# A change to a kernel

A Trainium2 kernel in raw Bass. Each change is traced through the code before it is run; then its result is given, and at the end why.

## The inputs

From the reference program:

~~~python
kernel_name = 'mk_dlrm_tower_d1_rec_r8_55f27a'
~~~

The reference program's inputs, by name, type and shape:

~~~text
r_dense_proj: float32 [2048, 128]
ids: int32 [2048, 26]
tbl_0: float32 [1000, 128]
tbl_1: float32 [1000, 128]
tbl_2: float32 [12500, 128]
tbl_3: float32 [1000, 128]
tbl_4: float32 [1250, 128]
tbl_5: float32 [125000, 128]
tbl_6: float32 [1250, 128]
tbl_7: float32 [12500, 128]
tbl_8: float32 [1000, 128]
tbl_9: float32 [1250, 128]
tbl_10: float32 [12500, 128]
tbl_11: float32 [1000, 128]
tbl_12: float32 [12500, 128]
tbl_13: float32 [1000, 128]
tbl_14: float32 [1250, 128]
tbl_15: float32 [1000, 128]
tbl_16: float32 [1250, 128]
tbl_17: float32 [12500, 128]
tbl_18: float32 [1000, 128]
tbl_19: float32 [12500, 128]
tbl_20: float32 [1000, 128]
tbl_21: float32 [1250, 128]
tbl_22: float32 [12500, 128]
tbl_23: float32 [1250, 128]
tbl_24: float32 [1000, 128]
tbl_25: float32 [1000, 128]
W_top1: float32 [607, 512]
b_top1: float32 [512]
W_top2: float32 [512, 256]
b_top2: float32 [256]
W_top3: float32 [256, 1]
~~~

## The kernel

This version passes the check below. Lines that stand in the diff are not repeated here, as marked.

~~~python
from contextlib import ExitStack
import numpy as np
import concourse.bass as bass
from concourse import mybir
F32 = mybir.dt.float32
F32R = mybir.dt.float32r
I32 = mybir.dt.int32
ACT = mybir.ActivationFunctionType
ALU = mybir.AluOpType
P = 128
D = 128
TABLES = 26
VECS = TABLES + 1
LOOKUPS = 10
LOOK_ROWS = 1000
LOOK_K = 125
LOOK_CH = LOOK_ROWS // LOOK_K
UNIT_CH = LOOK_CH // 2
LOAD_K = LOOK_K // 16 * 16
RAWS = 4
SLOTS = 5
HALF_UNITS = LOOKUPS // 2
GATHERS = TABLES - LOOKUPS
ROWS = 1 + GATHERS
ROW = 28
HALF = ROW // 2
FOLD = HALF - 1
QUAD = 32
PAIRS = VECS * (VECS - 1) // 2
# ... lines 30 to 38 stand in the diff
def pair_rows(fields):
    vector = [0] + [1 + f for f in fields]
    rows = []
    for i in range(FOLD):
        for p in range(VECS):
            a, b = (p, i + HALF) if p < i + HALF else (i, p - FOLD)
            a, b = sorted((vector[a], vector[b]))
            rows.append(a * VECS - a * (a + 1) // 2 + b - a - 1)
    return np.array(rows)
def build(nc, dense, ids, look_ids, tables, look_tables, w1_dense, w1_pairs, b1, w2, b2, w3,
          fold_mask, identity, row_numbers, out):
# ... lines 50 to 56 stand in the diff
            return ctx.enter_context(nc.sbuf_tensor(name, shape, dt))
        def psum(name, shape):
            return ctx.enter_context(nc.psum_tensor(name, shape, F32))
        def sem(name):
# ... lines 61 to 67 stand in the diff
        assert LOOKUPS % 2 == 0 and LOOKUPS % SLOTS == 0
        STEP_IDS = LOOKUPS // 2
        step_ids = [sb(f"step_ids{a}", [P, STEP_IDS, PAIR], I32) for a in range(2)]
        onehot = sb("onehot", [LOOK_K, SLOTS, UNIT_CH, PAIR], F32R)
        looked = sb("looked", [D, LOOKUPS, PAIR])
        row_no = sb("row_no", [P, LOOK_CH])
        gram_rows = sb("gram_rows", [P, 2, FOLD, QUAD])
        pair_rows_sb = sb("pair_rows_sb", [P, PAIRS])
        block_ip = pair_rows_sb[:, :].rearrange("p (i m) -> p i m", i=FOLD)
        dense_new = sb("dense_new", [D, PAIR])
        dense_T = sb("dense_T", [D, PAIR])
        pairs_T = sb("pairs_T", [P, CHUNKS, PAIR])
        h1_T = raw[3][:, 0:H1 // P * PAIR].rearrange("p (c b) -> p c b", c=H1 // P)
        h2_T = raw[0][:, 0:H2 // P * PAIR].rearrange("p (c b) -> p c b", c=H2 // P)
        y_col = raw[1][:, 0:2]
        w1_sb = sb("w1_sb", [P, 1 + CHUNKS, H1])
        w2_sb = sb("w2_sb", [P, H1 // P, H2])
        b2_sb = sb("b2_sb", [P, H2 // P])
        w3_sb = sb("w3_sb", [P, H2 // P])
        ident = sb("ident", [P, P])
        mask = sb("mask", [P, FOLD, FOLD], I32)
        look_odd = psum("look_odd", [D, 512])
        vec_act = [psum(f"vec_act{j}", [P, GROUP, P]) for j in range(2)]
        gram = psum("gram", [P, QUAD, QUAD])
# ... lines 92 to 108 stand in the diff
        ids_in = sem("ids_in")
        dense_in = [sem(f"dense_in{j}") for j in range(2)]
        gathered = [[sem(f"gathered{j}_{h}") for h in range(2)] for j in range(2)]
        step_ids_in = [sem(f"step_ids_in{a}") for a in range(2)]
# ... lines 113 to 124 stand in the diff
        pairs_ready, pairs_copied = sem("pairs_ready"), sem("pairs_copied")
        h1_ready, h1_copied = sem("h1_ready"), sem("h1_copied")
        h2_ready, h2_copied = sem("h2_ready"), sem("h2_copied")
        y_ready, y_copied, y_out = sem("y_ready"), sem("y_copied"), sem("y_out")
        def at(n):
            return bass.ds(n * P, P)
        def positive(n):
# ... lines 132 to 138 stand in the diff
            @block.sync
# ... lines 140 to 146 stand in the diff
                        sp.wait_ge(onehot_made, LOOKUPS * (s - 1))
                    first = a * LOOKUPS // 2
                    src = look_ids[first:first + STEP_IDS, bass.ds(pair * PAIR, PAIR)]
                    sp.dma_start(step_ids[a][:, :, :],
                                 src.unsqueeze(0).broadcast_to([P, STEP_IDS, PAIR])).then_inc(step_ids_in[a], 16)
                def load_table(f):
                    if f >= RAWS:
                        sp.wait_ge(table_split, f - RAWS + 1)
                    src = look_tables[f].rearrange("(p c) d -> p c d", c=LOOK_CH)
                    for rows in (slice(0, LOAD_K), slice(LOAD_K, LOOK_K)):
                        sp.dma_start(raw_table(f)[rows], src[rows]).then_inc(table_in[f], 16)
                def load_weight(dst, src):
                    sp.dma_start(dst, src).then_inc(weights_in, 16)
                sp.dma_start(ids_sb[:, :, :], ids).then_inc(ids_in, 16)
                sp.dma_start(row_no[:, :], row_numbers).then_inc(row_no_in, 16)
                load_step(0, 0, 0)
                load_table(0)
                sp.dma_start(ident[:, :], identity).then_inc(ident_in, 16)
                load_table(1)
                load_dense(0, 0)
                load_table(2)
                load_step(1, 1, 0)
                load_dense(1, 1)
                load_table(3)
                for f in range(4, LOOKUPS):
                    load_table(f)
                load_step(2, 0, 1)
                sp.dma_start(mask[:, :, :].rearrange("p i q -> p (i q)"), fold_mask).then_inc(mask_in, 16)
                load_weight(b2_sb[:, :], b2)
                load_weight(w3_sb[:, :], w3)
                load_weight(w1_sb[0:CHUNK, 1:3, :], w1_pairs[0:2 * CHUNK, :].rearrange("(c k) n -> k c n", k=CHUNK))
                load_weight(w1_sb[0:CHUNK, 3, :], w1_pairs[2 * CHUNK:3 * CHUNK, :])
                load_weight(w1_sb[CHUNK:CHUNK + 1, 3, :], b1)
                load_weight(w2_sb[:, :, :], w2.rearrange("(c k) n -> k c n", k=P))
                sp.wait_ge(table_split, LOOKUPS - RAWS + 1)
                sp.dma_start(w1_dense_raw, w1_dense.rearrange("(c k) n -> k c n", k=D)).then_inc(w1_dense_in, 16)
                load_step(3, 1, 1)
                load_dense(2, 0)
                load_dense(3, 1)
                with sp.Fori(2, pairs) as r:
                    load_step(2 * r, 0, r)
                    load_step(2 * r + 1, 1, r)
                    load_dense(2 * r, 0)
                    load_dense(2 * r + 1, 1)
                sp.wait_ge(y_out, 16 * (pairs + 1))
            @block.gpsimd
            def _(pool):
                def gather(t):
                    j = t % 2
                    if t >= 2:
                        pool.wait_ge(turned, GROUPS * (t - 1))
                        if t >= 3:
                            pool.wait_ge(gram_half1, t - 2)
                        pool.sem_inc(gather_begun, 1)
                    for k in range(GATHERS):
                        if k == HALF_GATHERS and t >= 2:
                            pool.wait_ge(gram_half0, t - 1)
                            pool.sem_inc(gather_begun, 1)
                        nc.gpsimd.indirect_dma_start(
                            out=vecs[j][:, 1 + k, :], out_offset=None, in_=tables[k],
                            in_offset=bass.IndirectOffsetOnAxis(ap=ids_sb[:, t, k:k + 1], axis=0),
                        ).then_inc(gathered[j][k // HALF_GATHERS], 16)
                pool.wait_ge(ids_in, 16)
                for t in range(tiles):
                    gather(t)
            @block.tensor
            def _(pe):
                def turn_group(t, j, q):
# ... lines 215 to 227 stand in the diff
                    for q in range(HALF_GROUPS) if half == 0 else range(HALF_GROUPS, GROUPS):
# ... lines 229 to 242 stand in the diff
                                         start=ch == 0, stop=False)
                        last = nc.tensor.matmul(bank, look_lo[:, f, ch, :], onehot[:, i % SLOTS, c, :],
                                                start=False, stop=ch == LOOK_CH - 1)
                    last.then_inc(onehot_used, 1)
                def pairs_out(t, bank=pairs_ps):
                    pe.wait_ge(folded, t + 1)
                    if positive(t):
                        pe.wait_ge(pairs_copied, t)
                    for c in range(CHUNKS):
                        last = nc.tensor.transpose(
                            bank[0:CHUNK, c, :],
                            pair_rows_sb[:, c * CHUNK:(c + 1) * CHUNK], ident[:, :])
                    last.then_inc(pairs_ready, 1)
                def layer1_operands(o):
                    cols = slice(o * P, (o + 1) * P)
                    operands = [(w1_sb[:, 0, cols], dense_T[:, :])]
                    for c in range(CHUNKS):
                        k = CHUNK + (c == CHUNKS - 1)
                        operands.append((w1_sb[0:k, 1 + c, cols], pairs_T[0:k, c, :]))
# ... lines 262 to 297 stand in the diff
                    for g in range(GRAM_PARTS[part], GRAM_PARTS[part + 1]):
                        for s in range(P // QUAD):
                            v = vecs_T[j][:, s * QUAD + g, :]
                            last = nc.tensor.matmul(
# ... lines 302 to 357 stand in the diff
                for i in range(LOOKUPS):
                    look_up(1, 1, 0, i)
                tile(0, 0, 0, first=True, mlp=False)
                tile(1, 1, 0, mlp=False)
                pe.wait_ge(w1d_summed, 1)
                pe.wait_ge(weights_in, 6 * 16)
                with pe.Fori(1, pairs - 1) as r:
# ... lines 365 to 389 stand in the diff
                        end = nc.tensor.matmul(hid1_end[o], *end_ops[o][c], start=False, stop=c == CHUNKS)
                    end.then_inc(h1_ready, 1)
                pe.wait_ge(y_copied, pairs - 1)
                for c, o in ((0, 0), (0, 1), (1, 0), (1, 1), (2, 0), (3, 0), (2, 1), (3, 1)):
                    if o == 0:
                        pe.wait_ge(h1_copied, 2 * (pairs - 1) + c + 1)
                    end = nc.tensor.matmul(hid2_end[o], *layer2_operand(o, c), start=c == 0, stop=c == H1 // P - 1)
                    if c == H1 // P - 1:
                        end.then_inc(h2_ready, 1)
# ... lines 399 to 410 stand in the diff
                    dve.wait_ge(gram_ready, t + 1)
                    nc.vector.transpose(gram_rows[:, :, :, :].rearrange("p h n m -> p (h n m)"),
                                        gram[:, :, 0:2 * FOLD].rearrange("p g n -> p n g")).then_inc(gram_turned, 1)
                    dve.wait_ge(gram_turned, t + 1)
                    if positive(t):
                        dve.wait_ge(pairs_ready, t)
                    nc.vector.tensor_copy(block_ip, gram_rows[:, 1, :, 0:VECS]).then_inc(half_copied, 1)
                    dve.wait_ge(half_copied, t + 1)
                    dve.sem_inc(fold_begun, 1)
                    nc.vector.copy_predicated(block_ip[:, :, HALF:VECS], mask[:, :, :],
                                              gram_rows[:, 0, :, 1:HALF]).then_inc(folded, 1)
                def make_unit(s, a, i, f, half):
                    if positive(LOOKUPS * s + i + 1 - SLOTS):
                        dve.wait_ge(onehot_used, LOOKUPS * s + i + 1 - SLOTS)
                    for c in range(UNIT_CH):
                        ch = half * UNIT_CH + c
                        last = nc.vector.tensor_scalar(
                            onehot[:, i % SLOTS, c, :], step_ids[a][0:LOOK_K, f - a * LOOKUPS // 2, :],
                            row_no[0:LOOK_K, ch:ch + 1], None, ALU.is_equal)
                    last.then_inc(onehot_made, 1)
                def take_low(f):
                    dve.wait_ge(table_high, f + 1)
                    nc.vector.tensor_tensor(look_lo[:, f, :, :], raw_table(f), look_hi[:, f, :, :].bitcast(F32),
                                            ALU.subtract).then_inc(table_split, 1)
                def tile(t, j, pair, first=False, look=True):
                    made = units(j)
                    def unit(i):
                        if look:
                            make_unit(t + 2, j, *made[i])
                    if look:
                        dve.wait_ge(step_ids_in[j], 16 * (pair + 2))
                    for i in range(HALF_UNITS):
                        unit(i)
                    if not first:
                        turn(t - 1)
                    for i in range(HALF_UNITS, LOOKUPS):
                        unit(i)
                nc.vector.memset(gram[:, 0:16, :], 0.0).then_inc(dve_set, 1)
                nc.vector.memset(gram[:, 16:32, :], 0.0).then_inc(dve_set, 1)
                nc.vector.memset(pairs_T[96:P, CHUNKS - 1, :], 1.0).then_inc(dve_set, 1)
                dve.wait_ge(row_no_in, 16)
                for s in range(2):
                    dve.wait_ge(step_ids_in[s], 16)
                    for i, f, half in units(s):
                        make_unit(s, s, i, f, half)
                        if half == 1:
                            take_low(f)
                tile(0, 0, 0, first=True)
                dve.wait_ge(mask_in, 16)
                tile(1, 1, 0)
                dve.wait_ge(w1_dense_in, 16)
                nc.vector.tensor_tensor(w1_sb[:, 0, :], w1_dense_raw[:, 0, :], w1_dense_raw[:, 1, :],
                                        ALU.add).then_inc(w1d_summed, 1)
                with dve.Fori(1, pairs - 1) as r:
                    tile(2 * r, 0, r)
                    tile(2 * r + 1, 1, r)
                last = tiles - 1
                turn(last - 2)
                turn(last - 1)
                def turn_half(h):
                    return nc.vector.transpose(gram_rows[:, h, :, :].rearrange("p n m -> p (n m)"),
                                               gram[:, :, h * FOLD:(h + 1) * FOLD].rearrange("p g n -> p n g"))
                dve.wait_ge(gram_ready, tiles)
                dve.wait_ge(folded, last)
                turn_half(1).then_inc(half_turned, 1)
                turn_half(0).then_inc(gram_turned, 1)
                dve.wait_ge(gram_turned, tiles)
                dve.wait_ge(half_copied, tiles)
                dve.sem_inc(fold_begun, 1)
                nc.vector.copy_predicated(block_ip[:, :, HALF:VECS], mask[:, :, :],
# ... lines 481 to 494 stand in the diff
                def copy_pairs(t, j, bank=pairs_ps):
                    act.wait_ge(pairs_ready, t + 1)
                    nc.scalar.copy(pairs_T[0:CHUNK, :, j * P:(j + 1) * P], bank[0:CHUNK, :, :]).then_inc(pairs_copied, 1)
                def relu1(m, half):
                    act.wait_ge(h1_ready, 2 * m + half + 1)
                    nc.scalar.activation(h1_T[:, 2 * half:2 * half + 2, :], hid1[:, :, :], ACT.Relu).then_inc(h1_copied, 1)
                def relu2(m):
                    act.wait_ge(h2_ready, m + 1)
                    nc.scalar.activation(h2_T[:, 0, :], hid2[:, 0, :], ACT.Relu, bias=b2_sb[:, 0:1])
                    nc.scalar.activation(h2_T[:, 1, :], hid2[:, 1, :], ACT.Relu,
                                         bias=b2_sb[:, 1:2]).then_inc(h2_copied, 1)
                def result(m, bank=y_ps):
                    act.wait_ge(y_ready, m + 1)
                    act.wait_ge(y_out, 16 * (m + 1))
                    nc.scalar.copy(y_col, bank).then_inc(y_copied, 1)
                    act.wait_ge(y_copied, m + 1)
# ... lines 511 to 554 stand in the diff
                act.sem_inc(y_out, 16)
                ahead = LOOKUPS // 2
                for k in range(ahead):
                    take_high(k)
                for s in range(2):
# ... lines 560 to 569 stand in the diff
                tile(0, 0, 0, first=True, mlp=False)
                act.wait_ge(dve_set, 3)
                act.wait_ge(weights_in, 6 * 16)
                tile(1, 1, 0, mlp=False)
                with act.Fori(1, pairs - 1) as r:
# ... lines 575 to 604 stand in the diff
    nc = bacc.Bacc("TRN2", target_bir_lowering=False, num_devices=1)
    w1 = np.asarray(inputs["W_top1"])
    dense = np.ascontiguousarray(inputs["r_dense_proj"])
    ids = np.asarray(inputs["ids"])
    small = [f for f in range(TABLES) if inputs[f"tbl_{f}"].shape[0] == LOOK_ROWS][:LOOKUPS]
    large = [f for f in range(TABLES) if f not in small]
    arrays = {
        "dense": dense,
        "ids": np.ascontiguousarray(ids[:, large].reshape(-1, P, GATHERS).transpose(1, 0, 2)),
        "look_ids": np.ascontiguousarray(ids[:, small].T),
        "w1_dense": np.ascontiguousarray(np.concatenate([w1[0:D], w1[D + PAIRS:]], axis=0)),
        "w1_pairs": np.ascontiguousarray(w1[D:D + PAIRS][pair_rows(large + small)]),
        "b1": np.ascontiguousarray(np.asarray(inputs["b_top1"]).reshape(1, H1)),
        "w2": np.ascontiguousarray(inputs["W_top2"]),
        "b2": np.ascontiguousarray(np.asarray(inputs["b_top2"]).reshape(H2 // P, P).T),
        "w3": np.ascontiguousarray(np.asarray(inputs["W_top3"]).reshape(H2 // P, P).T),
        "fold_mask": np.ascontiguousarray(np.broadcast_to(
            np.triu(np.ones((FOLD, FOLD), np.int32)).reshape(1, -1), (P, FOLD * FOLD))),
        "identity": np.eye(P, dtype=np.float32),
        "row_numbers": np.arange(P * LOOK_CH, dtype=np.float32).reshape(P, LOOK_CH),
    }
    for f in range(TABLES):
        arrays[f"tbl_{f}"] = np.ascontiguousarray(inputs[f"tbl_{f}"])
    ap = {name: nc.dram_tensor(name, a.shape, mybir.dt.from_np(a.dtype), kind="ExternalInput").ap()
          for name, a in arrays.items()}
    out = nc.dram_tensor("y", (P, dense.shape[0] // P), F32, kind="ExternalOutput").ap()
    build(nc, ap["dense"], ap["ids"], ap["look_ids"], [ap[f"tbl_{f}"] for f in large],
          [ap[f"tbl_{f}"] for f in small], ap["w1_dense"], ap["w1_pairs"], ap["b1"], ap["w2"], ap["b2"],
          ap["w3"], ap["fold_mask"], ap["identity"], ap["row_numbers"], out)
    r = run_bass_kernel_spmd(nc, [arrays], core_ids=[0])
    return np.ascontiguousarray(r.results[0]["y"].T).reshape(dense.shape[0], 1)
~~~

## The check

Each version is built for the chip and then run in the instruction-level simulator with its race detector on. The run must end, and the outputs must be finite and agree with the reference within bounds. A version can fail by a data race, a semaphore race, a deadlock, NaN or inf, wrong values, a read of memory that it has not written, or a refusal by the build. The simulator fills memory that was never written with NaN and refuses most reads of bytes that still belong to an earlier tile.

## Change 1, to the kernel above

~~~diff
--- before.py
+++ after.py
@@ -30,9 +30,13 @@
 CHUNKS = 3
 CHUNK = PAIRS // CHUNKS
 GROUP = 4
-GROUPS = -(-ROWS // GROUP)
+GROUPS = GATHERS // GROUP
 HALF_GATHERS = GATHERS // 2
 HALF_GROUPS = HALF_GATHERS // GROUP
+DUOS = LOOKUPS // 2
+DUO_BANK = (2, 0, 1, 0, 1)
+DUO_BACK = (5, 3, 3, 2, 2)
+EARLY = 4
 PARTS = 4
 GRAM_PARTS = tuple(QUAD * n // PARTS for n in range(PARTS + 1))
 H1, H2 = 512, 256
@@ -50,7 +54,7 @@
     batch = dense.shape[0]
     tiles = batch // P
     pairs = tiles // 2
-    assert tiles % 2 == 0 and pairs >= 3 and len(tables) == GATHERS and GROUPS == 5
+    assert tiles % 2 == 0 and pairs >= 3 and len(tables) == GATHERS and GROUPS == 4
     PAIR = 2 * P
     with ExitStack() as ctx:
         def sb(name, shape, dt=F32):
@@ -61,7 +65,8 @@
             return ctx.enter_context(nc.semaphore(name))
         ids_sb = sb("ids_sb", [P, tiles, GATHERS], I32)
         vecs = [sb(f"vecs{j}", [P, ROWS, D]) for j in range(2)]
-        vecs_T = [sb(f"vecs_T{j}", [D, P, ROW]) for j in range(2)]
+        vecs_both = sb("vecs_T", [D, 2, P, ROW])
+        vecs_T = [vecs_both[:, j, :, :] for j in range(2)]
         raw = [sb(f"raw{k}", [P, LOOK_CH * D]) for k in range(RAWS)]
         look_hi = sb("look_hi", [LOOK_K, LOOKUPS, LOOK_CH, D], F32R)
         look_lo = sb("look_lo", [LOOK_K, LOOKUPS, LOOK_CH, D], F32R)
@@ -92,17 +97,18 @@
         small = psum("small", [P, 512])
         hid1 = psum("hid1", [P, 2, PAIR])
         look_bank = psum("look_ps", [D, 512])
-        look_ps = [look_bank[:, 0:PAIR], look_odd[:, 0:PAIR]]
+        hid1_bank = hid1[:, :, :].rearrange("p o b -> p (o b)")
+        look_ps = [look_bank[:, :], look_odd[:, :], hid1_bank]
         pairs_ps = small[:, 0:CHUNKS * P].rearrange("p (c b) -> p c b", c=CHUNKS)
-        hid2 = small[:, :].rearrange("p (c b) -> p c b", c=H2 // P)
+        dense_ps = small[:, CHUNKS * P:(CHUNKS + 1) * P]
+        hid2 = hid1
         y_ps = small[:, 0:2]
-        hid1_bank = hid1[:, :, :].rearrange("p o b -> p (o b)")
-        pairs_end = [bank[:, 0:CHUNKS * P].rearrange("p (c b) -> p c b", c=CHUNKS) for bank in (look_bank, hid1_bank)]
+        pairs_end = look_bank[:, 0:CHUNKS * P].rearrange("p (c b) -> p c b", c=CHUNKS)
         gram_banks = gram[:, :, :].rearrange("p g n -> p (g n)")
         vec_banks = [bank[:, :, :].rearrange("p v b -> p (v b)") for bank in vec_act]
         hid1_end = [look_bank[:, 0:PAIR], gram_banks[:, 0:PAIR], gram_banks[:, 512:512 + PAIR], vec_banks[0][:, 0:PAIR]]
         hid2_end = [small[:, 0:PAIR], vec_banks[1][:, 0:PAIR]]
-        y_end = look_odd[:, 0:2]
+        y_ends = [hid1[:, 0, 0:2], look_odd[:, 0:2]]
         def raw_table(f):
             return raw[f % RAWS][0:LOOK_K, :].rearrange("p (c d) -> p c d", c=LOOK_CH)
         w1_dense_raw = raw[LOOKUPS % RAWS][:, 0:2 * H1].rearrange("p (c n) -> p c n", c=2)
@@ -113,12 +119,14 @@
         table_in = [sem(f"table_in{n}") for n in range(LOOKUPS)]
         table_high, table_split = sem("table_high"), sem("table_split")
         w1_dense_in = sem("w1_dense_in")
-        onehot_made, onehot_used, looked_up, merged = sem("onehot_made"), sem("onehot_used"), sem("looked_up"), sem("merged")
+        onehot_made, onehot_used, looked_up = sem("onehot_made"), sem("onehot_used"), sem("looked_up")
+        early_merged, late_merged = sem("early_merged"), sem("late_merged")
         gather_begun, fold_begun = sem("gather_begun"), sem("fold_begun")
         gram_half0, gram_half1 = sem("gram_half0"), sem("gram_half1")
         ident_in, weights_in, mask_in, row_no_in = sem("ident_in"), sem("weights_in"), sem("mask_in"), sem("row_no_in")
         dve_set, w1d_summed = sem("dve_set"), sem("w1d_summed")
         turned, copied = sem("turned"), sem("copied")
+        dense_turned, dense_placed = sem("dense_turned"), sem("dense_placed")
         dense_copied, dense_moved = sem("dense_copied"), sem("dense_moved")
         gram_ready, gram_turned = sem("gram_ready"), sem("gram_turned")
         half_turned, half_copied, folded = sem("half_turned"), sem("half_copied"), sem("folded")
@@ -132,7 +140,7 @@
             return not isinstance(n, int) or n > 0
         FIRST_TURN, SECOND_TURN = 4, 8
         def q_bank(j, q):
-            return (j * GROUPS + q) % 2
+            return q % 2
         def units(a):
             return [(i, (a * LOOKUPS + i) // 2, (a * LOOKUPS + i) % 2) for i in range(LOOKUPS)]
         with nc.Block() as block:
@@ -140,7 +148,7 @@
             def _(sp):
                 def load_dense(t, j):
                     if positive(t - 1):
-                        sp.wait_ge(turned, GROUPS * (t - 1))
+                        sp.wait_ge(dense_turned, t - 1)
                     sp.dma_start(vecs[j][:, 0, :], dense[at(t), :]).then_inc(dense_in[j], 16)
                 def load_step(s, a, pair):
                     if positive(s - 1):
@@ -215,13 +223,21 @@
                     n = GROUPS * t + q
                     if positive(n - 1):
                         pe.wait_ge(copied, n - 1)
-                    for v in range(q * GROUP, min(ROWS, (q + 1) * GROUP)):
-                        last = nc.tensor.transpose(vec_act[q_bank(j, q)][:, v - q * GROUP, :], vecs[j][:, v, :],
+                    for v in range(GROUP):
+                        last = nc.tensor.transpose(vec_act[q_bank(j, q)][:, v, :], vecs[j][:, 1 + q * GROUP + v, :],
                                                    ident[:, :])
                     last.then_inc(turned, 1)
+                def turn_dense(t, j, pair):
+                    pe.wait_ge(dense_in[j], 16 * (pair + 1))
+                    if positive(t):
+                        pe.wait_ge(dense_copied, t)
+                        pe.wait_ge(dense_placed, t)
+                    if positive(t - 2):
+                        pe.wait_ge(pairs_copied, t - 2)
+                    if j == 1 and positive(pair - 1):
+                        pe.wait_ge(y_copied, pair - 1)
+                    nc.tensor.transpose(dense_ps, vecs[j][:, 0, :], ident[:, :]).then_inc(dense_turned, 1)
                 def rows_in(j, pair, half):
-                    if half == 0:
-                        pe.wait_ge(dense_in[j], 16 * (pair + 1))
                     pe.wait_ge(gathered[j][half], 16 * HALF_GATHERS * (pair + 1))
                 def turn_half(t, j, pair, half):
                     rows_in(j, pair, half)
@@ -229,14 +245,15 @@
                         turn_group(t, j, q)
                 def look_up(s, a, pair, i):
                     _, f, half = units(a)[i]
-                    bank = look_ps[i // 2 % 2]
+                    duo = f // 2
+                    bank = look_ps[DUO_BANK[duo]][:, f % 2 * PAIR:(f % 2 + 1) * PAIR]
                     if isinstance(pair, int) and pair == 0 and half == 0:
                         pe.wait_ge(table_split, f + 1)
                     pe.wait_ge(onehot_made, LOOKUPS * s + i + 1)
-                    if half == 0 and i == 0 and positive(s):
-                        pe.wait_ge(looked_up, LOOKUPS // 2 * s)
-                    if half == 0 and i >= 4:
-                        pe.wait_ge(looked_up, LOOKUPS // 2 * s + i // 2 - 1)
+                    if half == 0 and f % 2 == 0 and positive(DUOS * pair + duo + 1 - DUO_BACK[duo]):
+                        pe.wait_ge(looked_up, DUOS * pair + duo + 1 - DUO_BACK[duo])
+                    if half == 0 and f == 0 and positive(pair - 2):
+                        pe.wait_ge(h2_copied, pair - 2)
                     for c in range(UNIT_CH):
                         ch = half * UNIT_CH + c
                         nc.tensor.matmul(bank, look_hi[:, f, ch, :], onehot[:, i % SLOTS, c, :],
@@ -262,36 +279,36 @@
                     return operands
                 def layer2_operand(o, c):
                     return w2_sb[:, c, o * P:(o + 1) * P], h1_T[:, c, :]
-                def layer1(m, half):
+                def layer1(m, half, look=True):
                     if half == 0:
                         pe.wait_ge(pairs_copied, 2 * m + 2)
                         pe.wait_ge(dense_moved, m + 1)
+                        if positive(m):
+                            pe.wait_ge(h2_copied, m)
+                        if look:
+                            pe.wait_ge(looked_up, DUOS * (m + 2) + 1)
                     if half == 1:
                         pe.wait_ge(h1_copied, 2 * m + 1)
                     for o in range(2):
                         for c, operand in enumerate(layer1_operands(2 * half + o)):
                             last = nc.tensor.matmul(hid1[:, o, :], *operand, start=c == 0, stop=c == CHUNKS)
                     last.then_inc(h1_ready, 1)
-                def layer2_begin(m, t):
-                    pe.wait_ge(h1_copied, 2 * m + 1)
-                    pe.wait_ge(pairs_copied, t)
-                    for c in range(H1 // P // 2):
-                        nc.tensor.matmul(hid2[:, 0, :], *layer2_operand(0, c), start=c == 0, stop=False)
-                def layer2_end(m):
+                def layer2(m):
                     pe.wait_ge(h1_copied, 2 * m + 2)
                     for o in range(H2 // P):
-                        for c in range(H1 // P // 2 if o == 0 else 0, H1 // P):
+                        for c in range(H1 // P):
                             last = nc.tensor.matmul(hid2[:, o, :], *layer2_operand(o, c),
-                                                 start=c == 0, stop=c == H1 // P - 1)
+                                                    start=c == 0, stop=c == H1 // P - 1)
                     last.then_inc(h2_ready, 1)
-                def layer2(m, t):
-                    layer2_begin(m, t)
-                    layer2_end(m)
-                def layer3(m):
+                def layer3(m, bank=y_ps):
                     pe.wait_ge(h2_copied, m + 1)
+                    if bank is y_ps:
+                        pe.wait_ge(dense_copied, 2 * m + 5)
+                        pe.wait_ge(dense_placed, 2 * m + 5)
+                        pe.wait_ge(pairs_copied, 2 * m + 3)
                     for h in range(2):
                         for c in range(H2 // P):
-                            last = nc.tensor.matmul(y_ps[:, h:h + 1], h2_T[:, c, h * P:(h + 1) * P], w3_sb[:, c:c + 1],
+                            last = nc.tensor.matmul(bank[:, h:h + 1], h2_T[:, c, h * P:(h + 1) * P], w3_sb[:, c:c + 1],
                                                     start=c == 0, stop=c == H2 // P - 1)
                     last.then_inc(y_ready, 1)
                 def gram_part(j, part):
@@ -302,56 +319,64 @@
                                 gram[s * QUAD:s * QUAD + VECS, g, 0:2 * FOLD], v[:, 0:VECS],
                                 v.rearrange("d (h n) -> d h n", h=2)[:, :, 0:FOLD], start=True, stop=True)
                     return last
-                def wait_for_vecs(t):
+                def wait_for_vecs(t, j, pair):
                     pe.wait_ge(copied, GROUPS * (t + 1))
-                    pe.wait_ge(merged, t + 1)
+                    pe.wait_ge(dense_placed, t + 1)
+                    if j == 0:
+                        pe.wait_ge(looked_up, DUOS * (pair + 1))
+                        if positive(pair):
+                            pe.wait_ge(early_merged, pair)
+                    elif positive(pair):
+                        pe.wait_ge(late_merged, 2 * pair)
                     if positive(t):
                         pe.wait_ge(gram_turned, t)
-                def gram_first(t, j):
-                    wait_for_vecs(t)
+                def gram_first(t, j, pair):
+                    wait_for_vecs(t, j, pair)
                     gram_part(j, 0).then_inc(gram_half0, 1)
                     gram_part(j, 1)
                 def gram_second(j):
                     gram_part(j, 2).then_inc(gram_half1, 1)
                     gram_part(j, 3).then_inc(gram_ready, 1)
-                def tile(t, j, pair, first=False, mlp=True):
+                def tile(t, j, pair, first=False, mlp=True, look=True):
                     n, k, ahead = t + 1, 1 - j, pair + j
                     def unit(i):
-                        look_up(t + 2, j, pair + 1, i)
+                        if look:
+                            look_up(t + 2, j, pair + 1, i)
+                    if mlp and j == 1:
+                        layer1(pair - 1, 1)
                     rows_in(k, ahead, 0)
                     unit(0)
                     turn_group(n, k, 0)
                     unit(1)
                     turn_group(n, k, 1)
+                    turn_dense(n, k, ahead)
                     if not first:
                         pairs_out(t - 1)
                     unit(2)
                     unit(3)
-                    if mlp and j == 0:
-                        layer1(pair - 1, 0)
+                    unit(4)
+                    gram_first(t, j, pair)
                     if mlp and j == 1:
-                        layer2(pair - 1, t)
-                    unit(4)
-                    gram_first(t, j)
+                        layer2(pair - 1)
                     unit(5)
                     rows_in(k, ahead, 1)
                     turn_group(n, k, 2)
                     unit(6)
                     turn_group(n, k, 3)
+                    unit(7)
                     if mlp and j == 0:
-                        layer1(pair - 1, 1)
-                    if mlp and j == 1:
-                        layer3(pair - 1)
-                    unit(7)
-                    turn_group(n, k, 4)
+                        layer1(pair - 1, 0, look)
                     unit(8)
                     unit(9)
                     gram_second(j)
+                    if mlp and j == 1:
+                        layer3(pair - 1)
                 pe.wait_ge(ident_in, 16)
                 pe.wait_ge(dve_set, 3)
                 for i in range(LOOKUPS):
                     if i == FIRST_TURN:
                         turn_half(0, 0, 0, 0)
+                        turn_dense(0, 0, 0)
                     if i == SECOND_TURN:
                         turn_half(0, 0, 0, 1)
                     look_up(0, 0, 0, i)
@@ -365,25 +390,20 @@
                     tile(2 * r, 0, r)
                     tile(2 * r + 1, 1, r)
                 last = tiles - 1
-                turn_half(last, 1, pairs - 1, 0)
-                pairs_out(last - 2)
-                gram_first(last - 1, 0)
-                layer1(pairs - 2, 0)
-                turn_half(last, 1, pairs - 1, 1)
-                gram_second(0)
+                tile(last - 1, 0, pairs - 1, look=False)
                 layer1(pairs - 2, 1)
-                gram_first(last, 1)
+                gram_first(last, 1, pairs - 1)
                 gram_second(1)
-                pairs_out(last - 1, bank=pairs_end[0])
-                layer2(pairs - 2, last - 1)
-                pairs_out(last, bank=pairs_end[1])
+                pairs_out(last - 1, bank=pairs_end)
+                layer2(pairs - 2)
+                pairs_out(last)
                 pe.wait_ge(dense_moved, pairs)
                 pe.wait_ge(gram_turned, tiles)
                 pe.wait_ge(pairs_copied, last)
                 end_ops = [layer1_operands(o) for o in range(H1 // P)]
                 for o in range(H1 // P):
                     nc.tensor.matmul(hid1_end[o], *end_ops[o][0], start=True, stop=False)
-                layer3(pairs - 2)
+                layer3(pairs - 2, y_ends[0])
                 pe.wait_ge(pairs_copied, tiles)
                 for o in range(H1 // P):
                     for c in range(1, 1 + CHUNKS):
@@ -399,12 +419,12 @@
                 pe.wait_ge(h2_copied, pairs + 1)
                 for h in range(2):
                     for c in range(H2 // P):
-                        end = nc.tensor.matmul(y_end[:, h:h + 1], h2_T[:, c, h * P:(h + 1) * P], w3_sb[:, c:c + 1],
+                        end = nc.tensor.matmul(y_ends[1][:, h:h + 1], h2_T[:, c, h * P:(h + 1) * P], w3_sb[:, c:c + 1],
                                                start=c == 0, stop=c == H2 // P - 1)
                 end.then_inc(y_ready, 1)
             def copy_group(engine_copy, bank, j, q):
-                lo, hi = q * GROUP, min(ROWS, (q + 1) * GROUP)
-                return engine_copy(vecs_T[j][:, :, lo:hi], bank[:, 0:hi - lo, :].rearrange("d v b -> d b v"))
+                lo = 1 + q * GROUP
+                return engine_copy(vecs_T[j][:, :, lo:lo + GROUP], bank[:, :, :].rearrange("d v b -> d b v"))
             @block.vector
             def _(dve):
                 def turn(t):
@@ -481,14 +501,17 @@
                                           gram_rows[:, 0, :, 1:HALF]).then_inc(folded, 1)
             @block.scalar
             def _(act):
-                def copy(t, j, pair, q):
-                    bank = vec_act[q_bank(j, q)]
+                def copy(t, j, q):
                     act.wait_ge(turned, GROUPS * t + q + 1)
-                    if q == 0:
-                        if j == 0 and positive(pair):
-                            act.wait_ge(dense_moved, pair)
-                        nc.scalar.copy(dense_new[:, j * P:(j + 1) * P], bank[:, 0, :]).then_inc(dense_copied, 1)
-                    copy_group(nc.scalar.copy, bank, j, q).then_inc(copied, 1)
+                    copy_group(nc.scalar.copy, vec_act[q_bank(j, q)], j, q).then_inc(copied, 1)
+                def copy_dense(t, j, pair):
+                    act.wait_ge(dense_turned, t + 1)
+                    if positive(t - 1):
+                        act.wait_ge(pairs_ready, t - 1)
+                    if j == 0 and positive(pair):
+                        act.wait_ge(dense_moved, pair)
+                    nc.scalar.copy(dense_new[:, j * P:(j + 1) * P], dense_ps).then_inc(dense_copied, 1)
+                    nc.scalar.copy(vecs_T[j][:, :, 0], dense_ps).then_inc(dense_placed, 1)
                 def move_dense(pair):
                     act.wait_ge(dense_copied, 2 * pair + 2)
                     nc.scalar.copy(dense_T[:, :], dense_new[:, :]).then_inc(dense_moved, 1)
@@ -511,44 +534,65 @@
                     act.dma_start(out[:, bass.ds(2 * m, 2)], y_col).then_inc(y_out, 16)
                 def take_looked(s, a, pair, i):
                     _, f, half = units(a)[i]
-                    if half == 1:
-                        if f == 0 and positive(pair):
-                            act.wait_ge(merged, 2 * pair)
-                        act.wait_ge(onehot_used, LOOKUPS * s + i + 1)
-                        nc.scalar.copy(looked[:, f, :], look_ps[i // 2 % 2]).then_inc(looked_up, 1)
-                def merge(t, j, pair):
-                    act.wait_ge(looked_up, LOOKUPS * (pair + 1))
-                    nc.scalar.copy(vecs_T[j][:, :, ROWS:VECS].rearrange("d b v -> d v b"),
-                                   looked[:, :, j * P:(j + 1) * P]).then_inc(merged, 1)
-                def tile(t, j, pair, first=False, mlp=True):
+                    if half == 0 or f % 2 == 0:
+                        return
+                    duo, lo = f // 2, f - 1
+                    bank = look_ps[DUO_BANK[duo]]
+                    tables = bank.rearrange("d (v j b) -> d v j b", v=2, j=2)
+                    act.wait_ge(onehot_used, LOOKUPS * s + i + 1)
+                    if isinstance(pair, int) and pair == 0:
+                        nc.scalar.copy(vecs_both[:, :, :, ROWS + lo:ROWS + f + 1].rearrange("d j b v -> d v j b"),
+                                       tables).then_inc(looked_up, 1)
+                    elif f < EARLY:
+                        if f == 1 and positive(pair - 1):
+                            act.wait_ge(early_merged, pair - 1)
+                            act.wait_ge(late_merged, 2 * pair - 3)
+                        nc.scalar.copy(looked[:, lo:f + 1, :].rearrange("d v b -> d (v b)"), bank).then_inc(looked_up, 1)
+                    else:
+                        if f == EARLY + 1 and positive(pair - 1):
+                            act.wait_ge(late_merged, 2 * (pair - 1))
+                        nc.scalar.copy(vecs_T[0][:, :, ROWS + lo:ROWS + f + 1].rearrange("d b v -> d v b"),
+                                       tables[:, :, 0, :])
+                        nc.scalar.copy(looked[:, lo:f + 1, P:PAIR], tables[:, :, 1, :]).then_inc(looked_up, 1)
+                def merge(j, pair, early):
+                    fs = slice(0, EARLY) if early else slice(EARLY, LOOKUPS)
+                    act.wait_ge(looked_up, DUOS * pair + fs.stop // 2)
+                    done = early_merged if j == 0 else late_merged
+                    nc.scalar.copy(vecs_T[j][:, :, ROWS + fs.start:ROWS + fs.stop].rearrange("d b v -> d v b"),
+                                   looked[:, fs, j * P:(j + 1) * P]).then_inc(done, 1)
+                def tile(t, j, pair, first=False, mlp=True, look=True):
                     n, k = t + 1, 1 - j
                     def unit(i):
-                        take_looked(t + 2, j, pair + 1, i)
+                        if look:
+                            take_looked(t + 2, j, pair + 1, i)
+                    if mlp and j == 1:
+                        relu1(pair - 1, 1)
+                    copy(n, k, 0)
+                    copy(n, k, 1)
                     if j == 1:
                         move_dense(pair)
-                    copy(n, k, pair + j, 0)
-                    copy(n, k, pair + j, 1)
                     if not first:
                         copy_pairs(t - 1, 1 - j)
-                    if j == 0:
-                        merge(t, 0, pair)
-                        merge(t + 1, 1, pair)
+                    copy_dense(n, k, pair + j)
+                    if j == 0 and not first:
+                        merge(1, pair, True)
+                    if j == 1:
+                        merge(0, pair + 1, True)
                     unit(1)
                     unit(3)
+                    copy(n, k, 2)
+                    unit(5)
+                    copy(n, k, 3)
+                    if j == 0 and not first:
+                        merge(1, pair, False)
+                    unit(7)
                     if mlp and j == 0:
                         relu1(pair - 1, 0)
                     if mlp and j == 1:
                         relu2(pair - 1)
-                    copy(n, k, pair + j, 2)
-                    unit(5)
-                    copy(n, k, pair + j, 3)
-                    if mlp and j == 0:
-                        relu1(pair - 1, 1)
+                    unit(9)
                     if mlp and j == 1:
                         result(pair - 1)
-                    unit(7)
-                    copy(n, k, pair + j, 4)
-                    unit(9)
                 def take_high(f):
                     act.wait_ge(table_in[f], 2 * 16)
                     nc.scalar.copy(look_hi[:, f, :, :], raw_table(f)).then_inc(table_high, 1)
@@ -560,10 +604,11 @@
                     for i, f, half in units(s):
                         if s == 0 and i == FIRST_TURN:
                             for q in range(HALF_GROUPS):
-                                copy(0, 0, 0, q)
+                                copy(0, 0, q)
+                            copy_dense(0, 0, 0)
                         if s == 0 and i == SECOND_TURN:
                             for q in range(HALF_GROUPS, GROUPS):
-                                copy(0, 0, 0, q)
+                                copy(0, 0, q)
                         take_looked(s, s, 0, i)
                         if half == 1 and f + ahead < LOOKUPS:
                             take_high(f + ahead)
@@ -575,30 +620,23 @@
                     tile(2 * r, 0, r)
                     tile(2 * r + 1, 1, r)
                 last = tiles - 1
-                for q in range(HALF_GROUPS):
-                    copy(last, 1, pairs - 1, q)
-                copy_pairs(last - 2, 1)
-                merge(last - 1, 0, pairs - 1)
-                merge(last, 1, pairs - 1)
-                relu1(pairs - 2, 0)
-                for q in range(HALF_GROUPS, GROUPS):
-                    copy(last, 1, pairs - 1, q)
+                tile(last - 1, 0, pairs - 1, look=False)
                 relu1(pairs - 2, 1)
                 move_dense(pairs - 1)
-                copy_pairs(last - 1, 0, pairs_end[0])
+                copy_pairs(last - 1, 0, pairs_end)
                 act.wait_ge(half_turned, 1)
                 act.wait_ge(pairs_ready, last)
                 nc.scalar.copy(block_ip, gram_rows[:, 1, :, 0:VECS]).then_inc(half_copied, 1)
                 relu2(pairs - 2)
-                copy_pairs(last, 1, pairs_end[1])
-                result(pairs - 2)
+                copy_pairs(last, 1)
+                result(pairs - 2, y_ends[0])
                 for o in range(H1 // P):
                     act.wait_ge(h1_ready, 2 * (pairs - 1) + o + 1)
                     nc.scalar.activation(h1_T[:, o, :], hid1_end[o], ACT.Relu).then_inc(h1_copied, 1)
                 for o in range(H2 // P):
                     act.wait_ge(h2_ready, pairs - 1 + o + 1)
                     nc.scalar.activation(h2_T[:, o, :], hid2_end[o], ACT.Relu, bias=b2_sb[:, o:o + 1]).then_inc(h2_copied, 1)
-                result(pairs - 1, y_end)
+                result(pairs - 1, y_ends[1])
 def kernel(**inputs):
     import concourse.bacc as bacc
     from concourse.bass_utils import run_bass_kernel_spmd
~~~

### Trace

1. The hunks in order.
- Constants: `GROUPS` goes from 5 to 4; `DUOS`, `DUO_BANK`, `DUO_BACK` and `EARLY` are added.
- Allocations: one `vecs_both` holds both `vecs_T` halves. The lookup banks are `look_bank`, `look_odd` and `hid1_bank`. `dense_ps` takes columns 384:512 of `small`, `hid2` becomes `hid1`, and `y_ends` is new.
- Semaphores: `merged` is split into `early_merged` and `late_merged`; `dense_turned` and `dense_placed` are added.
- SP: `load_dense` waits on `dense_turned`.
- PE: `turn_dense` is new; lookups run in duos; layer 2 runs whole in `hid1`; `layer3` has new waits; tile order and epilogue change.
- ACT: `copy_dense`, `take_looked`, `merge`, tile order and epilogue change.

2. Space and shapes. `vecs_both` has 2·128·28 fp32 per partition, the sum of the two old tensors. PSUM is `look_odd` 1, `vec_act` 2, `gram` 2, `small` 1, `hid1` 1, `look_ps` 1, which makes 8 banks. `tables` is [128,2,2,128], and its destination `"d j b v -> d v j b"` has the same shape with three free dimensions. ACT may read PSUM and write SBUF. The local name `tables` in `take_looked` does not reach the Pool's `tables[k]`. Nothing is refused here.

3. Transpose groups. With n = 4t+q, bank `q % 2` equals n % 2. `wait_ge(copied, n - 1)` covers group n-2, the bank's last reader. Four groups from `1 + q * GROUP` cover rows 1..16, and `vecs_T` columns 1..16 match. Column 0 comes from `copy_dense`, and 17..26 from lookups. Column 27 is never read, since the right operand takes 0..12 and 14..26.

4. Duo banks. Does every reuse wait for its last reader? For pair p the waits are: duo 0, 5p-4 (old duo 0); duo 1, 5p-1 (old duo 3, bank 0); duo 2, 5p (old duo 4, bank 1); duo 3, 5p+2 (duo 1); duo 4, 5p+3 (duo 2). Each is exact. Both tables of a duo share a bank, and the odd table's `start` clears bits after the even table's group has ended. By the Trainium skill's PSUM page only bits are cleared, not data, so the even half survives.

5. In the loop `hid1` has three users. In tile 2r, duo 0 belongs to pair r+1 and waits `h2_copied` r-1, the count of relu2(r-2), which ran in tile 2r-1. `layer1(r-1,0)` then waits `looked_up` 5(r+1)+1, exactly that duo 0, which ACT takes at unit 3 before its `relu1`. In tile 2r+1, `layer1(r-1,1)` waits `h1_copied` 2r-1 and `layer2` waits 2r, so both relu reads are over. At r=1 the wait is for 0. No bank conflict.

6. `small`. In tile t, PE writes dense n=t+1, then pairs t-1. Could ACT read `dense_ps` during the pairs transposes? `copy_dense` waits `pairs_ready` n-1 = t, which `pairs_out(t-1)` gives. The next `turn_dense` waits `dense_copied`, `dense_placed` and `pairs_copied`. `layer3(m)` runs in tile 2m+3, where dense index 2m+4 gives 2m+5 and pairs index 2m+2 gives 2m+3, as its waits say. In tile 2m+4, `turn_dense` with j=1 and pair=m+2 waits `y_copied` m+1, the right count.

7. Dense data. `load_dense(t)` waits `dense_turned` t-1, the turn of t-2 in the same buffer. `move_dense(r)` follows `relu1(r-1,1)` on ACT, whose `h1_ready` wait proves the last read of `dense_T` and the old `pairs_T` is done. `copy_dense` with j=0 waits `dense_moved`, before either half of `dense_new` is rewritten.

8. Merges. Pair 0 is written straight into `vecs_both`. For pair 1, duos 0 and 1 go to `looked` in tile 0; `merge(0,1,True)` in tile 1 gives `early_merged` 1; tile 2's two merges give `late_merged` 1 and 2. `gram_first(2,0,1)` waits `looked_up` 10 and `early_merged` 1; `gram_first(3,1,1)` waits `late_merged` 2. In general these are r and 2r. At pair 0 with j=1 there is no lookup wait, but tile 0's gram on the same queue already waited `looked_up` 5.

9. Overwriting. `looked` early for pair r+1 waits `early_merged` r and `late_merged` 2r-1; late waits 2r. Both are exact. Can a direct write into `vecs_T[0]` in tile 2r+1 meet gram 2r? Its `onehot_used` wait names a lookup issued after gram 2r, and matmuls complete in program order. The merges sit behind `turned` waits with the same effect. Two ACT copies share one increment on the second; ACT is strict FIFO by the Trainium skill, and `relu2` relies on the same shape.

10. Deadlock in a middle pair. In tile 2r ACT runs copies 0 and 1, pairs, dense, the early merge, unit 3, copies 2 and 3, the late merge, unit 7 and relu1. PE emits the matching producers in that order: groups 0 and 1, dense, pairs, units 2 to 4, gram, groups 2 and 3, unit 7, layer1. `pairs_out` needs `folded` t. DVE reaches `turn(t-1)` after five units, and those need `step_ids_in` and the previous step's slots, already used. In tile 2r+1, relu1 comes first on ACT and layer1 first on PE; relu2 follows `layer2`, and `layer3` precedes `result`. Each needed count has an earlier producer.

11. Prologue. `turn_dense(0)` at i=4 meets `copy_dense(0)` at i=4. Duo 3 in step 1 needs `looked_up` 2, taken at f=3 in step 0. ACT's `take_high(f+5)` needs `take_low(f+1)`, whose unit needs `onehot_used` 2f-1; PE gives that without ACT progress past f. SP's `load_dense(2,0)` sits behind `onehot_made` 20, which the prologue makes. No cycle.

12. Epilogue. `tile(last-1, look=False)` turns the last tile; `y_copied` pairs-2 was produced in the loop's last trip. `pairs_out(last-1)` uses `look_bank`, free after `looked_up` 5·pairs. `pairs_out(last)` uses `small` after `dense_placed` tiles and `pairs_copied` last. It needs `folded` tiles, hence ACT's `half_copied`, which comes before relu2 and needs only `pairs_ready` last. `layer3(pairs-2, y_ends[0])` writes `hid1` after `h2_copied` pairs-1. `hid2_end[0]` in `small` follows `pairs_copied` tiles; `y_ends[1]` in `look_odd` follows the last lookup copy.

13. No wait on `gather_begun` stands in DVE `turn`. The printed Pool waits use 4(t-1) turned groups, all of index t-2, and the gram half increments keep their places relative to the turns. The printed lines show no cycle there.

14. Weighing. No fault was found. The riskiest new access is the lookup of duo 0 into `hid1`, shared with layers 1 and 2; `pe.wait_ge(h2_copied, pair - 2)` and `pe.wait_ge(looked_up, DUOS * (m + 2) + 1)` close it. The second is `dense_ps` beside `pairs_ps`, closed by `act.wait_ge(pairs_ready, t - 1)`. The forecast is a pass, with the remaining doubt in the many counts.

Verdict before the run: it passes the check (chance of passing: 86 in 100).

### Result

The version passed the check.

## Why change 1 passed

A near version failed with a data race:

~~~text
PsumBankConflict: PSUM bank conflict (core 0): PE WRITE(look_ps) and the earlier Activation READ(look_ps) both use PSUM bank 7, partitions 0-31, and nothing orders them: the earlier instruction is Activation instruction #6 and engine PE is only synchronized with Activation instructions through #3.
Prior Instruction I-3218 : ACT TensorCopy wait:S[onehot_used]>=2 out=[dt.float32@vecs_T_set+17:[[7168, 128], [28, 256]]] in=[dt.float32@look_ps_set:[[512, 128], [1, 256]]]  update:S[looked_up]++1
[cut]
~~~

From that version to this one (the hunks that bear on the fault; 11 others are left out):

~~~diff
--- before.py
+++ after.py
@@ -34,7 +34,8 @@
 HALF_GATHERS = GATHERS // 2
 HALF_GROUPS = HALF_GATHERS // GROUP
-LOOK_SLOT = (0, 1, 2, 0, 1, 2, 0, 1, 2, 3)
-SLOT_BACK = (4, 4, 4, 3, 3, 3, 3, 3, 3, 10)
-EARLY = LOOKUPS // 2
+DUOS = LOOKUPS // 2
+DUO_BANK = (2, 0, 1, 0, 1)
+DUO_BACK = (5, 3, 3, 2, 2)
+EARLY = 4
 PARTS = 4
 GRAM_PARTS = tuple(QUAD * n // PARTS for n in range(PARTS + 1))
@@ -97,9 +98,10 @@
         hid1 = psum("hid1", [P, 2, PAIR])
         look_bank = psum("look_ps", [D, 512])
-        look_ps = [bank[:, h * PAIR:(h + 1) * PAIR] for h in range(2) for bank in (look_bank, look_odd)]
+        hid1_bank = hid1[:, :, :].rearrange("p o b -> p (o b)")
+        look_ps = [look_bank[:, :], look_odd[:, :], hid1_bank]
         pairs_ps = small[:, 0:CHUNKS * P].rearrange("p (c b) -> p c b", c=CHUNKS)
         dense_ps = small[:, CHUNKS * P:(CHUNKS + 1) * P]
         hid2 = hid1
-        y_ps = hid1[:, 0, 0:2]
+        y_ps = small[:, 0:2]
         pairs_end = look_bank[:, 0:CHUNKS * P].rearrange("p (c b) -> p c b", c=CHUNKS)
         gram_banks = gram[:, :, :].rearrange("p g n -> p (g n)")
@@ -240,10 +246,13 @@
                 def look_up(s, a, pair, i):
                     _, f, half = units(a)[i]
-                    bank = look_ps[LOOK_SLOT[f]]
+                    duo = f // 2
+                    bank = look_ps[DUO_BANK[duo]][:, f % 2 * PAIR:(f % 2 + 1) * PAIR]
                     if isinstance(pair, int) and pair == 0 and half == 0:
                         pe.wait_ge(table_split, f + 1)
                     pe.wait_ge(onehot_made, LOOKUPS * s + i + 1)
-                    if half == 0 and positive(LOOKUPS * pair + f + 1 - SLOT_BACK[f]):
-                        pe.wait_ge(looked_up, LOOKUPS * pair + f + 1 - SLOT_BACK[f])
+                    if half == 0 and f % 2 == 0 and positive(DUOS * pair + duo + 1 - DUO_BACK[duo]):
+                        pe.wait_ge(looked_up, DUOS * pair + duo + 1 - DUO_BACK[duo])
+                    if half == 0 and f == 0 and positive(pair - 2):
+                        pe.wait_ge(h2_copied, pair - 2)
                     for c in range(UNIT_CH):
                         ch = half * UNIT_CH + c
@@ -518,23 +535,27 @@
                 def take_looked(s, a, pair, i):
                     _, f, half = units(a)[i]
-                    if half == 0:
+                    if half == 0 or f % 2 == 0:
                         return
-                    bank = look_ps[LOOK_SLOT[f]]
+                    duo, lo = f // 2, f - 1
+                    bank = look_ps[DUO_BANK[duo]]
+                    tables = bank.rearrange("d (v j b) -> d v j b", v=2, j=2)
                     act.wait_ge(onehot_used, LOOKUPS * s + i + 1)
                     if isinstance(pair, int) and pair == 0:
-                        nc.scalar.copy(vecs_both[:, :, :, ROWS + f],
-                                       bank.rearrange("d (j b) -> d j b", j=2)).then_inc(looked_up, 1)
+                        nc.scalar.copy(vecs_both[:, :, :, ROWS + lo:ROWS + f + 1].rearrange("d j b v -> d v j b"),
+                                       tables).then_inc(looked_up, 1)
                     elif f < EARLY:
-                        if f == 0 and positive(pair - 1):
-                            act.wait_ge(late_merged, 2 * pair - 1)
-                        nc.scalar.copy(looked[:, f, :], bank).then_inc(looked_up, 1)
+                        if f == 1 and positive(pair - 1):
+                            act.wait_ge(early_merged, pair - 1)
+                            act.wait_ge(late_merged, 2 * pair - 3)
+                        nc.scalar.copy(looked[:, lo:f + 1, :].rearrange("d v b -> d (v b)"), bank).then_inc(looked_up, 1)
                     else:
-                        if f == EARLY and positive(pair - 1):
+                        if f == EARLY + 1 and positive(pair - 1):
                             act.wait_ge(late_merged, 2 * (pair - 1))
-                        nc.scalar.copy(vecs_T[0][:, :, ROWS + f], bank[:, 0:P])
-                        nc.scalar.copy(looked[:, f, P:PAIR], bank[:, P:PAIR]).then_inc(looked_up, 1)
+                        nc.scalar.copy(vecs_T[0][:, :, ROWS + lo:ROWS + f + 1].rearrange("d b v -> d v b"),
+                                       tables[:, :, 0, :])
+                        nc.scalar.copy(looked[:, lo:f + 1, P:PAIR], tables[:, :, 1, :]).then_inc(looked_up, 1)
                 def merge(j, pair, early):
                     fs = slice(0, EARLY) if early else slice(EARLY, LOOKUPS)
-                    act.wait_ge(looked_up, LOOKUPS * pair + fs.stop)
+                    act.wait_ge(looked_up, DUOS * pair + fs.stop // 2)
                     done = early_merged if j == 0 else late_merged
                     nc.scalar.copy(vecs_T[j][:, :, ROWS + fs.start:ROWS + fs.stop].rearrange("d b v -> d v b"),
~~~

The easiest place to break is bank sharing in the lookups. The deciding rule is in the Trainium skill's PSUM page: two engines on one bank and quadrant collide even at disjoint columns.

Here `look_ps = [look_bank[:, :], look_odd[:, :], hid1_bank]` gives each duo a whole bank. ACT reads it only after the odd table's `onehot_used`, in one copy or in two, and `looked_up` rises with the last of them. `pe.wait_ge(looked_up, DUOS * pair + duo + 1 - DUO_BACK[duo])` waits for the last lookup copy out of the bank, and duo 0, whose bank is `hid1`, also waits for `h2_copied`: for pair 0, duo 3 waits for 2 and duo 4 for 3, while duos 0 to 2 start on three different banks.

The near version cut `look_bank` into slots 0 and 2. Table 0 used slot 0 and table 2 used slot 2, with `SLOT_BACK[2]` = 4, so 0 + 2 + 1 - 4 = -1 and PE did not wait. The message's ACT read, with `wait:S[onehot_used]>=2` and columns 0 to 255, is table 0's copy. The PE instruction is not named in the printed part, but table 2's first matmul into the upper half fits: its `table_split` wait for 3 rests on `table_high` 3, which is ACT instruction #3, and table 0's copy is #6, after five `take_high` copies. Slots kept the bytes apart but not the bank. On a chip the same page predicts a collision error and wrong reads (not run).

The trace in hindsight. The forecast was right. Step 4 decided it: the waits 5p-4, 5p-1, 5p, 5p+2 and 5p+3 recount correctly, each naming the last duo in that bank. Its question was about the reader of the whole bank, which is what the near version got wrong. Steps 5, 6, 8, 9 and 11 recount correctly too, and so do the counts of step 12. Step 12 is wrong that ACT's `half_copied` copy needs only `pairs_ready` last: it also waits for `half_turned` 1, which does no harm, since DVE gives it after `gram_ready` tiles and `folded` last, both produced earlier. Step 10 says that PE emits in ACT's order, but PE turns dense before pairs while ACT copies pairs before dense; this is also harmless, since `copy_dense` waits for those pairs anyway. Step 14 ranked `hid1` and `dense_ps` as riskiest, while the near run shows `look_ps` failing. Step 13 found no cycle; the pass settles that no deadlock arises there in the simulator.

To carry over. When a change packs several lookup results into one PSUM bank, check that each write waits for the last read of the whole bank by another engine, not only of the columns it reuses.
